# A change to a kernel

A Trainium2 kernel in raw Bass. Each change is traced through the code before it is run; then its result is given, and at the end why.

## The inputs

From the reference program:

~~~python
kernel_name = 'mk_gnn_ffn_d4_gnn_r16_ae2ca6'
~~~

The reference program's inputs, by name, type and shape:

~~~text
x: float32 [3125, 256]
src: int32 [100000]
dst: int32 [100000]
edge_attr_2: float32 [100000, 2]
edge_attr_3: float32 [100000, 3]
edge_weight: float32 [100000]
L0_gnn_W: float32 [256, 256]
L0_gnn_b: float32 [256]
L0_gnn_W1: float32 [256, 256]
L0_gnn_b1: float32 [256]
L0_gnn_W2: float32 [256, 256]
L0_gnn_b2: float32 [256]
L0_ffn_router_w: float32 [8, 256]
L0_ffn_w1: float32 [8, 256, 256]
L0_ffn_b1: float32 [8, 256]
L0_ffn_w2: float32 [8, 256, 256]
L0_ffn_b2: float32 [8, 256]
L1_gnn_W_forward: float32 [64, 256]
L1_gnn_W_reverse: float32 [64, 256]
L1_gnn_attn_forward: float32 [1, 4, 64]
L1_ffn_Wr: float32 [256, 8]
L1_ffn_br: float32 [8]
L1_ffn_ln_g: float32 [8, 256]
L1_ffn_ln_b: float32 [8, 256]
L1_ffn_W1: float32 [8, 256, 1024]
L1_ffn_b1: float32 [8, 1024]
L1_ffn_W2: float32 [8, 1024, 256]
L1_ffn_b2: float32 [8, 256]
L2_gnn_W: float32 [256, 256]
L2_gnn_a_src: float32 [8, 32]
L2_gnn_a_dst: float32 [8, 32]
L2_gnn_edge_W: float32 [256, 3]
L2_gnn_edge_b: float32 [256]
L2_gnn_bias: float32 [256]
L2_ffn_Wg: float32 [8, 256]
L2_ffn_bg: float32 [8]
L2_ffn_W1: float32 [8, 1024, 256]
L2_ffn_b1: float32 [8, 1024]
L2_ffn_W2: float32 [8, 256, 1024]
L2_ffn_b2: float32 [8, 256]
L3_gnn_W: float32 [3, 256, 256]
L3_gnn_b: float32 [3, 256]
L3_ffn_gate_w: float32 [256, 8]
L3_ffn_gate_b: float32 [8]
L3_ffn_w1: float32 [8, 256, 1024]
L3_ffn_b1: float32 [8, 1024]
L3_ffn_w2: float32 [8, 1024, 256]
L3_ffn_b2: float32 [8, 256]
~~~

## The kernel

This version passes the check below. Parts that the changes do not touch are left out, as marked.

~~~python
import math
from contextlib import ExitStack
import numpy as np
import concourse.bass as bass
from concourse import mybir
F32 = mybir.dt.float32
BF16 = mybir.dt.bfloat16
I32 = mybir.dt.int32
ALU = mybir.AluOpType
ACT = mybir.ActivationFunctionType
AX = mybir.AxisListType
P = 128
N = 3125
D = 256
KD = D // P
NB = -(-N // P)
NP = NB * P
E = 100000
EC = -(-E // P)
U = 16
NT = -(-((E + NB * (P - 1)) // P) // U) * U
LOOPS = NT // U
GROUP = 4
UP = 8
RW = 8
AW = D + 8
EXPERTS = 8
HEADS1, F1 = 4, 64
HEADS2, F2 = 8, 32
UN = 5
CT = 5
CH = CT * P
CHUNKS = NB // CT
HALF = CH // 2
BANK = (0, 1, 2, 3, 1)
CAPACITY = max(1, math.ceil(1.25 * N / EXPERTS))
# ... lines 37 to 42 stand in the diff
RB = {"L1": 304, "L2": 312, "L3": 320}
PARAMS = 328
class Phase:
    def __init__(self, nc, label):
        self.nc, self.label, self.stack, self.sems = nc, label, ExitStack(), []
    def sem(self, name):
        s = self.stack.enter_context(self.nc.semaphore(f"{self.label}_{name}"))
        self.sems.append(s)
        return s
# ... lines 52 to 57 left out
                def _(pool):
                    for s in self.sems:
                        pool.sem_clear(s)
        self.stack.close()
        return False
class Steps:
    def __init__(self, eng, sem):
        self.eng, self.sem, self.base, self.n = eng, sem, 0, 0
    def at(self, base):
        self.base, self.n = base, 0
    def then(self, ins):
        ins.then_inc(self.sem, 1)
        self.n += 1
        self.eng.wait_ge(self.sem, self.base + self.n)
def cols(t, start, count):
    return t[:, bass.ds(start, count)]
def view3(ap, b):
    return ap.rearrange("p (a b) -> p a b", b=b)
def spread(ap, shape):
    return ap.to_broadcast(shape)
def settle(pool, sem, count, S, scrap):
    pool.wait_ge(sem, count)
    pool.tensor_tensor(scrap, S.ones[:, 0:1], S.ones[:, 0:1], ALU.mult)
def place_records(pool, S, o, s_staged):
    full, width, rec, table, sloti = EC // UP * UP, o.width, o.rec, o.table, o.slots
    s_out, so_far = S.records_stored, list(S.stored_so_far)
    stage = S.T[:, 0:UP * width]
    slots = S.T[:, UP * RW:UP * RW + UP].bitcast(I32)
    scrap = S.T[:, 100:101]
    def group(k, g, n, sent, staged):
# ... lines 88 to 90 left out
        pool.tensor_copy(stage[:, g * GROUP * width:(g * GROUP + n) * width],
                         cols(rec, k * width, n * width)).then_inc(s_staged, 1)
        pool.tensor_copy(slots[:, g * GROUP:g * GROUP + n], cols(sloti, k, n)).then_inc(s_staged, 1)
# ... lines 94 to 114 left out
        self.name, self.ends, self.key, self.table, self.width, self.load = name, ends, key, table, width, load
        self.rec = rec
        self.slot, self.slots = area[:, 0:EC], area[:, EC:2 * EC].bitcast(I32)
        self.lanes, self.small = area[:, 2 * EC:3 * EC].bitcast(I32), area[:, 3 * EC:]
def rank_edges(nc, S, o, beside=None):
    A = S.A
# ... lines 121 to 123 left out
    ones = A[:, 4 * EC:5 * EC]
# ... lines 125 to 131 left out
    tiles = small[:, 64:64 + NB]
    incl = small[:, 96:96 + NB]
    base = small[:, 128:128 + NB]
# ... lines 135 to 143 left out
        s_dve, s_tot, s_cum = ph.sem("vector_step"), ph.sem("totals_ready"), ph.sem("prefix_ready")
# ... lines 145 to 147 left out
            def _(sp):
                sp.dma_start(endi, S.in_ends).then_inc(s_load, 16)
                sp.dma_start(o.rec, o.load).then_inc(s_load, 16)
                sp.wait_ge(s_pad, 1)
                half = NT // 2
                main = o.table[0:P * NT, :].rearrange("(p h t) w -> h p (t w)", p=P, h=2)
                for h in range(2):
                    sp.dma_start(main[h], pad).then_inc(s_fill, 16)
                sp.wait_ge(s_fill, 32)
            @block.gpsimd
            def _(pool):
                pool.iota(tiln.bitcast(I32), [[1, NT]], base=0, channel_multiplier=0).then_inc(s_iota, 1)
                if beside is not None:
                    place_records(pool, S, beside, s_staged)
# ... lines 162 to 230 left out
            def _(pe):
                pe.wait_ge(s_tot, NB)
                pe.matmul(S.ps[:, 0, 0:NB], S.before, tot, start=True, stop=True)
                pe.matmul(S.ps[:, 1, 0:NB], S.ones, tot, start=True, stop=True).then_inc(s_cum, 1)
# ... lines 235 to 241 left out
    rank_edges(nc, S, by_dst, beside=by_src)
    degrees(nc, S, beside=by_dst)
# ... lines 244 to 247 left out
            def _(sp):
                load_records(sp, S.rec_d, S.sorted_d, s_load)
# ... lines 250 to 255 left out
        s_tile, s_hot, s_mm, s_dve = (ph.sem(n) for n in ("tiles_spread", "one_hots_made", "tiles_multiplied", "vector_step"))
# ... lines 257 to 260 left out
            def _(sp):
                load_records(sp, S.rec_s, S.sorted_s, s_load)
            @block.gpsimd
            def _(pool):
                place_records(pool, S, beside, s_staged)
# ... lines 266 to 298 left out
            def _(act):
                act.wait_ge(s_deg, 1)
                act.activation(S.dinv, S.dinv, ACT.Sqrt).then_inc(s_root, 1)
                act.activation(S.out_norm, S.out_norm, ACT.Sqrt).then_inc(s_root, 1)
# ... lines 303 to 309 left out
                def tile(b, t, start, stop):
                    pe.wait_ge(s_hot, t + 1)
                    pe.matmul(S.ps[:, 2, 0:2 * NB], row[:, b, :], hit[:, b, :],
                              start=start, stop=stop).then_inc(s_mm, 1)
# ... lines 314 to 351 left out
    def take(count, width, dtype=F32):
        words = count * width * (2 if dtype == BF16 else 4) // 4
        v = region[:, at[0]:at[0] + words]
        at[0] += words
        assert at[0] <= region.shape[-1]
        if dtype != F32:
            v = v.bitcast(dtype)
        return v.rearrange("p (b n) -> p b n", b=count)
# ... lines 360 to 362 left out
def clear_accumulator(nc, S):
    with nc.Block() as block:
        @block.vector
        def _(dve):
            dve.memset(S.A, 0.0)
# ... lines 368 to 373 left out
        s_rows, gathered = S.rows_gathered, S.gathered
# ... lines 375 to 379 left out
            def _(pool):
                gather(pool, S, rec, width, S.rows256, G, IB, s_rows, s_mm, s_index)
# ... lines 382 to 398 left out
            def _(pe):
                pe.sem_inc(s_mm, U)
                with pe.Fori(0, LOOPS) as i:
                    for b in range(U):
                        pe.wait_ge(s_rows[b], gathered + i * 16 + 16)
                        pe.wait_ge(s_hot, i * U + b + 1)
                        pe.matmul(S.ps[:, b % 4, 0:D], hot[:, b % 4, :], G[:, b, :],
                                  start=True, stop=True).then_inc(s_mm, 1)
def score_edges(nc, S):
    take = buffers(S.T)
# ... lines 409 to 414 left out
        s_rows, gathered = S.rows_gathered, S.gathered
        S.gathered += LOOPS * 16
        s_index = ph.sem("indices_copied")
        s_done, s_dve = ph.sem("tiles_scored"), ph.sem("vector_step")
        with nc.Block() as block:
            @block.gpsimd
            def _(pool):
                pool.sem_inc(s_done, U)
                gather(pool, S, S.rec_d, RW, S.rows8, G, IB, s_rows, s_done, s_index)
# ... lines 424 to 438 left out
    top = S.T[:, 5 * NT:5 * NT + 4]
# ... lines 440 to 442 left out
        s_dve, s_top, s_all, s_neg, s_exp = (ph.sem(n) for n in ("vector_step", "partition_maxima", "maxima", "negated", "exponentials"))
# ... lines 444 to 458 left out
            def _(pool):
                pool.wait_ge(s_top, 1)
                pool.partition_all_reduce(allmax, top, P, S.RMAX).then_inc(s_all, 1)
            @block.scalar
            def _(act):
                act.wait_ge(s_neg, 1)
                for h in range(HEADS1):
                    act.activation(C3[:, :, h:h + 1], C3[:, :, h:h + 1], ACT.Exp, bias=neg[:, h:h + 1]).then_inc(s_exp, 1)
                act.wait_ge(s_exp, HEADS1)
def attend_edges(nc, S):
    clear_accumulator(nc, S)
    take = buffers(S.T)
# ... lines 471 to 474 left out
        s_rows, gathered = S.rows_gathered, S.gathered
# ... lines 476 to 481 left out
            def _(pool):
                gather(pool, S, rec, RW, S.rows128, G, IB, s_rows, s_msg, s_index)
            @block.scalar
            def _(act):
                with act.Fori(0, LOOPS) as i:
                    for b in range(U):
                        t = i * U + b
                        act.wait_ge(s_rows[b], gathered + i * 16 + 16)
                        act.wait_ge(s_mm, t + U - 7)
                        act.copy(R[:, b % 8, D:AW], cols(S.C, t * 8, 8))
                        act.activation(m0[:, b % 8, :], G[:, b, 0:F1], ACT.Copy,
                                       scale=word(rec, RW, t, 2)).then_inc(s_fwd, 1)
# ... lines 494 to 520 left out
            def _(pe):
                pe.sem_inc(s_mm, U)
                with pe.Fori(0, LOOPS) as i:
                    for b in range(U):
                        t = i * U + b
                        pe.wait_ge(s_ready, t + 1)
                        pe.matmul(S.ps[:, b % 4, 0:AW], hot[:, b % 8, :], R[:, b % 8, :],
                                  start=True, stop=True).then_inc(s_mm, 1)
def edge_logits(nc, S):
    take = buffers(S.T)
# ... lines 531 to 548 left out
    rec, C, M, ps = S.rec_d, S.C, S.M, S.ps
    with Phase(nc, "l2logits") as ph:
        s_rows, gathered = S.rows_gathered, S.gathered
        S.gathered += LOOPS * 16
        s_index = ph.sem("indices_copied")
        s_c, s_w, s_split, s_used = (ph.sem(n) for n in ("constants", "edge_weights", "weights_split", "maxima"))
        s_hot, s_att, s_tr, s_hotT = (ph.sem(n) for n in ("one_hot", "attributes", "transposed", "one_hot_T"))
        s_dst, s_enc, s_relu = (ph.sem(n) for n in ("dst_rows", "encoded", "encoded_relu"))
        s_prod, s_dots, s_sum, s_al = (ph.sem(n) for n in ("product", "dots", "dots_and_src", "logits"))
        s_alT, s_alTs, s_spread, s_tm, s_store = (ph.sem(n) for n in (
            "logits_T", "logits_T_copied", "logits_spread", "tile_maxima", "logits_stored"))
        with nc.Block() as block:
            @block.sync
            def _(sp):
                for q in range(6):
                    sp.dma_start(left[q * words:(q + 1) * words, :], S.in_edge_w).then_inc(s_w, 16)
                sp.dma_start(pick, S.in_pick).then_inc(s_w, 16)
                sp.wait_ge(s_w, 112)
            @block.gpsimd
            def _(pool):
                pool.sem_inc(s_sum, U)
                gather(pool, S, rec, RW, S.rows8, G, IB, s_rows, s_sum, s_index)
# ... lines 571 to 699 left out
        s_dve = ph.sem("vector_step")
# ... lines 701 to 715 left out
    take = buffers(S.T)
    G, IB = take(U, D), take(1, U)[:, 0, :].bitcast(I32)
    take = buffers(S.H)
# ... lines 719 to 721 left out
    rec, C, ps = S.rec_d, S.C, S.ps
    with Phase(nc, "l2attend") as ph:
        s_rows, gathered = S.rows_gathered, S.gathered
        S.gathered += LOOPS * 16
        s_index, s_c, s_half = ph.sem("indices_copied"), ph.sem("constants"), ph.sem("one_hot_bf16")
        s_hot, s_tr, s_hotT, s_m, s_z, s_ex, s_R, s_mm, s_acc = (ph.sem(n) for n in (
            "one_hot", "transposed", "one_hot_T", "maxima", "shifted", "exponentials", "rows_weighted",
            "tiles_multiplied", "tiles_added"))
        with nc.Block() as block:
            @block.gpsimd
            def _(pool):
                gather(pool, S, rec, RW, S.rows256, G, IB, s_rows, s_R, s_index)
# ... lines 734 to 765 left out
                def transposes(i, b):
                    t, j = i * U + b, b % 2
                    pe.wait_ge(s_half, t + 1)
                    pe.transpose(hotp(j), hotb[:, b % 4, :], idb).then_inc(s_tr, 1)
# ... lines 770 to 797 left out
def layer_stats(nc, S, label, again=False):
# ... lines 799 to 802 left out
        s_stat, s_dve, s_var, s_root = (ph.sem(n) for n in ("tile_stats", "vector_step", "variances", "roots"))
# ... lines 804 to 828 left out
            def _(act):
                for n in range(1 + again):
                    act.wait_ge(s_var, n + 1)
                    act.activation(S.inv2, tmp2, ACT.Sqrt).then_inc(s_root, 1)
def project(nc, S, label, scratch, prepare, prepare_steps, width, weights, finish, finish_steps,
            stores=(), keep=None, loads=(), out_width=AW):
    take = buffers(scratch)
    rows, rowsT, out = take(UN, D), take(UN, D), take(UN, out_width)
    ps = S.ps
    tr = lambda j: ps[:, j % 3, 0:D]
    pr = lambda j: ps[:, 3 + j, 0:width]
    with Phase(nc, label) as ph:
        s_load = ph.sem("weights_loaded")
        s_rows, s_tr, s_rowsT, s_prod, s_out, s_fin, s_prep = (ph.sem(n) for n in (
            "rows_ready", "transposed", "transposed_copied", "multiplied", "finished", "finish_step", "prepare_step"))
        s_kept = ph.sem("kept")
        s_store = [ph.sem(f"stored_{j}") for j in range(UN)]
        with nc.Block() as block:
# ... lines 847 to 883 left out
            def _(pe):
# ... lines 885 to 888 left out
                with pe.Fori(0, NB // UN) as i:
# ... lines 890 to 895 left out
                    for j in range(UN):
                        pe.wait_ge(s_rowsT, i * UN + j + UN + 1)
                        pe.wait_ge(s_out, i * UN + j + 1)
                        for k in range(KD):
                            last = pe.matmul(pr(j), rowsT[:, j, k * P:(k + 1) * P], weights[:, k, :],
# ... lines 901 to 903 left out
            def _(act):
                act.sem_inc(s_rowsT, UN)
                with act.Fori(0, NB // UN) as i:
                    for j in range(UN):
                        act.wait_ge(s_tr, i * UN + j + UN + 1)
# ... lines 909 to 913 left out
            def _(pool):
                if keep is not None:
                    pool.sem_inc(s_kept, UN)
                    k3 = keep.rearrange("p (k n) -> p k n", k=KD)
                    with pool.Fori(0, NB // UN) as i:
                        for j in range(UN):
                            pool.wait_ge(s_rowsT, i * UN + j + UN + 1)
                            pool.tensor_copy(k3[:, :, bass.ds((i * UN + j) * P, P)],
                                             rowsT[:, j, :].rearrange("p (k n) -> p k n", k=KD)).then_inc(s_kept, 1)
# ... lines 923 to 927 left out
def moe_prepare(nc, S, layer, residual=False):
# ... lines 929 to 931 left out
    bias = S.PRM[:, RB[layer]:RB[layer] + EXPERTS] if layer in RB else None
# ... lines 933 to 941 left out
    def finish(dve, t, product, out, step):
        if again:
            return dve.scalar_tensor_tensor(cols(S.logits, t * EXPERTS, EXPERTS), product, cols(S.inv2, t, 1), bias,
                                            ALU.mult, ALU.add)
        if bias is not None:
            return dve.tensor_tensor(cols(S.logits, t * EXPERTS, EXPERTS), product, bias, ALU.add)
        return dve.tensor_copy(cols(S.logits, t * EXPERTS, EXPERTS), product)
    project(nc, S, f"{layer}router", S.A, prepare, int(again or residual), EXPERTS, wr, finish, 0,
            keep=S.T, out_width=8)
def route(nc, S, layer):
    n = NB * EXPERTS
# ... lines 953 to 960 stand in the diff
        s_dve, s_exp, s_in, s_chosen, s_count = (ph.sem(x) for x in ("vector_step", "exponentials", "shifted", "chosen", "counts"))
        with nc.Block() as block:
            @block.vector
            def _(dve):
                st = Steps(dve, s_dve)
                op = lambda *a: st.then(dve.tensor_tensor(*a))
                st.then(dve.tensor_scalar(e3(rank), spread(S.iota[:, 0:EXPERTS].unsqueeze(1), [P, NB, EXPERTS]),
                                          -1.0, float(EXPERTS), ALU.mult, ALU.add))
                if layer == "L2":
                    st.then(dve.tensor_copy(prob, S.logits))
                else:
                    st.then(dve.tensor_reduce(m, e3(S.logits), AX.X, ALU.max))
                    dve.tensor_tensor(e3(work), e3(S.logits), wide(m), ALU.subtract).then_inc(s_in, 1)
                    dve.wait_ge(s_exp, 1)
# ... lines 975 to 980 stand in the diff
                    op(eq, eq, rank, ALU.mult)
                    st.then(dve.tensor_reduce(r, e3(eq), AX.X, ALU.max))
# ... lines 983 to 1007 stand in the diff
                    st.then(dve.tensor_scalar(s, v2, 1.0, None, ALU.add))
                    st.then(dve.reciprocal(v1, s))
                    op(v2, v2, v1, ALU.mult)
                else:
                    op(s, v1, v2, ALU.add)
                    if layer == "L0":
                        st.then(dve.tensor_scalar(s, s, 1e-12, None, ALU.max))
# ... lines 1015 to 1020 stand in the diff
            @block.scalar
            def _(act):
                act.wait_ge(s_in, 1) if layer in ("L0", "L1", "L2", "L3") else None
                if layer == "L2":
                    act.activation(v2, v2, ACT.Exp).then_inc(s_exp, 1)
                else:
# ... lines 1027 to 1036 stand in the diff
    W2 = [S.CW[:, 4096 + q * 2048:4096 + q * 2048 + MT * D].rearrange("p (k n) -> p k n", k=MT) for q in range(2)]
    hT = S.H[:, 0:MT * CH].rearrange("p (m n) -> p m n", m=MT)
    B2 = [S.H[:, 8 * CH + q * D:8 * CH + (q + 1) * D] for q in range(2)]
    yb = S.H[:, 8 * CH + 2 * D:8 * CH + 4 * D].rearrange("p (b n) -> p b n", b=2)
    scaled = layer == "L1"
    xe = S.A[:, 0:KD * CH].rearrange("p (k n) -> p k n", k=KD)
    x3 = S.T.rearrange("p (k n) -> p k n", k=KD)
    ps = S.ps
    per_expert = CHUNKS * CT
    with Phase(nc, f"{layer}experts") as ph:
        s_w = [ph.sem(f"weights_{q}") for q in range(2)]
        s_x, s_h, s_hT, s_y, s_yb, s_add = (ph.sem(x) for x in ("scaled_tokens", "hidden", "hidden_T", "outputs", "biased", "added"))
        with nc.Block() as block:
            @block.sync
            def _(sp):
                def load(e, q):
                    sp.dma_start(W1[q], w1[bass.ds(e * D, D), :].rearrange("(k p) n -> p k n", p=P)).then_inc(s_w[q], 16)
                    sp.dma_start(W2[q], w2[bass.ds(e * hidden, hidden), :].rearrange("(k p) n -> p k n", p=P)).then_inc(s_w[q], 16)
                    sp.dma_start(B2[q], b2[:, bass.ds(e * D, D)]).then_inc(s_w[q], 16)
                for q in range(2):
                    load(q, q)
                with sp.Fori(1, EXPERTS // 2) as pair:
                    for q in range(2):
                        sp.wait_ge(s_add, (pair * 2 + q - 1) * per_expert + 1)
                        load(pair * 2 + q, q)
            @block.tensor
            def _(pe):
                pe.sem_inc(s_h, 1)
                pe.sem_inc(s_y, 1)
                with pe.Fori(0, EXPERTS // 2) as pair:
                    for q in range(2):
                        with pe.Fori(0, CHUNKS) as c:
                            step = (pair * 2 + q) * CHUNKS + c
                            pe.wait_ge(s_w[q], pair * 48 + 48)
                            if scaled:
                                pe.wait_ge(s_x, step + 1)
                            for m in range(MT):
                                pe.wait_ge(s_hT, step * MT + m + 1)
                                for h in range(2):
                                    for k in range(KD):
                                        x = (xe[:, k, h * HALF:(h + 1) * HALF] if scaled
                                             else x3[:, k, bass.ds(c * CH + h * HALF, HALF)])
                                        last = pe.matmul(ps[:, 2 * (m % 2) + h, 0:HALF], W1[q][:, k, m * P:(m + 1) * P], x,
                                                         start=(k == 0), stop=(k == KD - 1))
                                last.then_inc(s_h, 1)
                            for n in range(CT):
                                if n == 0:
                                    pe.wait_ge(s_hT, step * MT + MT + 2)
                                pe.wait_ge(s_yb, step * CT + n + 1)
                                for m in range(MT):
                                    last = pe.matmul(ps[:, 4 + BANK[n], 0:D], hT[:, m, n * P:(n + 1) * P], W2[q][:, m, :],
                                                     start=(m == 0), stop=(m == MT - 1))
                                last.then_inc(s_y, 1)
            @block.scalar
            def _(act):
                act.sem_inc(s_hT, 2)
                with act.Fori(0, EXPERTS // 2) as pair:
                    for q in range(2):
                        with act.Fori(0, CHUNKS) as c:
                            step = (pair * 2 + q) * CHUNKS + c
                            act.wait_ge(s_y, step * CT + 1)
                            for m in range(MT):
                                act.wait_ge(s_h, step * MT + m + 2)
                                bias = cols(S.PRM, B1[layer] + (pair * 2 + q) * MT + m, 1)
                                act.activation(hT[:, m, :].rearrange("p (h n) -> p h n", h=2),
                                               ps[:, 2 * (m % 2):2 * (m % 2) + 2, 0:HALF], func,
                                               bias=bias).then_inc(s_hT, 1)
            @block.vector
            def _(dve):
                dve.sem_inc(s_yb, 2)
                dve.sem_inc(s_add, 1)
                with dve.Fori(0, EXPERTS // 2) as pair:
                    for q in range(2):
                        def scale(c):
                            for k in range(KD):
                                col = (pair * 2 + q) * KD + k
                                last = dve.tensor_scalar(xe[:, k, :], x3[:, k, bass.ds(c * CH, CH)],
                                                         cols(S.PRM, LN_G + col, 1), cols(S.PRM, LN_B + col, 1),
                                                         ALU.mult, ALU.add)
                            last.then_inc(s_x, 1)
                        with dve.Fori(0, CHUNKS) as c:
                            step = (pair * 2 + q) * CHUNKS + c
                            dve.wait_ge(s_w[q], pair * 48 + 48)
                            if scaled:
                                dve.wait_ge(s_h, step * MT + 1)
                                scale(c)
                            for n in range(CT):
                                t = step * CT + n
                                dve.wait_ge(s_y, t + 2)
                                dve.wait_ge(s_add, t + 1)
                                dve.tensor_tensor(yb[:, n % 2, :], ps[:, 4 + BANK[n], 0:D], B2[q], ALU.add).then_inc(s_yb, 1)
                                dve.wait_ge(s_yb, t + 3)
                                to = cols(target, (c * CT + n) * D, D)
                                dve.scalar_tensor_tensor(to, yb[:, n % 2, :],
                                                         cols(S.comb, (c * CT + n) * EXPERTS + pair * 2 + q, 1), to,
                                                         ALU.mult, ALU.add).then_inc(s_add, 1)
def build(nc, a, out):
# ... lines 1134 to 1139 stand in the diff
    S.rows128 = dram("node_rows_128", (NP, P))
    S.rows8 = dram("node_rows_8", (NP, 8))
    S.in_ends, S.raw_d, S.raw_s, S.in_edge_w, S.in_pick = a["ends"], a["records_d"], a["records_s"], a["edge_w"], a["pick"]
    with ExitStack() as ctx:
        def sb(name, width, dtype=F32, parts=P):
            return ctx.enter_context(nc.sbuf_tensor(name, [parts, width], dtype))[:, :]
        S.X, S.H, S.T = sb("X", NB * D), sb("H", NB * AW), sb("T", KD * NP)
# ... lines 1147 to 1152 stand in the diff
        S.logits, S.comb = sb("logits", NB * EXPERTS), sb("comb", NB * EXPERTS)
        (S.mean, S.rstd, S.rstd2, S.inv2, S.dinv, S.out_deg, S.out_norm, S.in_norm, S.both) = (
            sb(name, NB) for name in ("mean", "rstd", "rstd2", "inv2", "dinv", "out_deg", "out_norm", "in_norm", "both"))
        S.ps = ctx.enter_context(nc.psum_tensor("ps", [P, 8, 512], F32))[:, :, :]
# ... lines 1157 to 1180 stand in the diff
                st.then(dve.tensor_copy(S.iota, numbers))
                st.then(dve.tensor_copy(ownf, own))
                st.then(dve.tensor_scalar(S.ident, S.iota, ownf, None, ALU.is_equal))
                st.then(dve.tensor_scalar(S.before, S.iota, ownf, None, ALU.is_gt))
def chunked(w):
    return w.rearrange("(k p) n -> p k n", p=P)
def first_graph(nc, S, a):
    layer_stats(nc, S, "L0gstats")
# ... lines 1189 to 1209 left out
def added(S, bias):
# ... lines 1211 to 1214 left out
def fold_attention(nc, S, label, W, width, loads, pairs):
    with Phase(nc, label) as ph:
        s_load, s_mm, s_dve = ph.sem("loaded"), ph.sem("folded"), ph.sem("copied")
        with nc.Block() as block:
            @block.sync
            def _(sp):
                for dst, src in loads:
                    sp.dma_start(dst, src).then_inc(s_load, 16)
                sp.wait_ge(s_load, 16 * len(loads))
            @block.tensor
            def _(pe):
                pe.wait_ge(s_load, 16 * len(loads))
                for k in range(KD):
                    for left, right, at in pairs:
                        n = right[0].shape[-1]
                        for c, (l, r) in enumerate(zip(left, right)):
                            last = pe.matmul(S.ps[:, k, at:at + n], l[:, k * P:(k + 1) * P], r,
# ... lines 1232 to 1234 left out
            def _(dve):
                dve.wait_ge(s_mm, 1)
                first = min(at for _, _, at in pairs)
                dve.tensor_copy(W[:, :, first:width], S.ps[:, 0:KD, first:width]).then_inc(s_dve, 1)
                dve.wait_ge(s_dve, 1)
# ... lines 1240 to 1256 left out
        s_dve, s_count, s_root = ph.sem("vector_step"), ph.sem("counts"), ph.sem("roots")
        with nc.Block() as block:
            @block.scalar
            def _(act):
                act.wait_ge(s_count, 1)
                act.activation(S.in_norm, S.in_norm, ACT.Sqrt).then_inc(s_root, 1)
            @block.vector
            def _(dve):
                st = Steps(dve, s_dve)
                count = view3(S.A, AW)[:, :, D + HEADS1:D + HEADS1 + 1].rearrange("p t a -> p (t a)")
                dve.tensor_scalar(S.in_norm, count, 1.0, None, ALU.max).then_inc(s_count, 1)
                dve.wait_ge(s_root, 1)
                st.then(dve.reciprocal(S.in_norm, S.in_norm))
def normalise_heads(nc, S, label, heads, guard, bias=None):
# ... lines 1271 to 1274 left out
        s_dve, s_load = ph.sem("vector_step"), ph.sem("bias_loaded")
        with nc.Block() as block:
            @block.sync
            def _(sp):
                if bias is not None:
                    sp.dma_start(brow, bias).then_inc(s_load, 16)
                    sp.wait_ge(s_load, 16)
# ... lines 1282 to 1314 left out
def fourth_graph(nc, S, a):
    layer_stats(nc, S, "L3gstats")
    with Phase(nc, "L3in") as ph:
        s_dve, s_rows, s_store = ph.sem("vector_step"), ph.sem("rows"), ph.sem("stored")
        with nc.Block() as block:
            @block.vector
            def _(dve):
                Steps(dve, s_dve).then(dve.tensor_tensor(S.both, S.rstd, S.out_norm, ALU.mult))
                with dve.Fori(0, NB) as t:
                    dve.tensor_scalar(cols(S.H, t * D, D), cols(S.X, t * D, D), cols(S.mean, t, 1), cols(S.both, t, 1),
                                      ALU.subtract, ALU.mult).then_inc(s_rows, 1)
            @block.sync
            def _(sp):
                sp.wait_ge(s_rows, NB)
                sp.dma_start(S.rows256.rearrange("(t p) n -> p t n", p=P), view3(S.H[:, 0:NB * D], D)).then_inc(s_store, 16)
                sp.wait_ge(s_store, 16)
# ... lines 1331 to 1337 left out
    for hop in range(3):
        aggregate(nc, S, f"L3edges{hop}", S.rec_d, RW, S.ends_d, False)
        last = hop == 2
# ... lines 1341 to 1343 left out
def finish(nc, S, out):
    Y = S.A[:, 0:NB * D]
    odd, fills = S.H[:, 0:NB * D], S.T[:, 0:4]
    with Phase(nc, "finish") as ph:
        s_dve, s_out = ph.sem("vector_step"), ph.sem("stored")
        s_done = ph.sem("nodes_ready")
        with nc.Block() as block:
            @block.vector
            def _(dve):
# ... lines 1353 to 1359 left out
                dve.tensor_tensor(S.X, S.X, Y, ALU.add).then_inc(s_done, 1)
            @block.sync
            def _(sp):
                sp.wait_ge(s_done, 1)
                full = N // P
                sp.dma_start(out[0:full * P, :].rearrange("(t p) n -> p t n", p=P),
                             view3(S.X, D)[:, 0:full, :]).then_inc(s_out, 16)
                rest = N - full * P
                sp.dma_start(out[full * P:N, :], S.X[0:rest, full * D:(full + 1) * D]).then_inc(s_out, 16)
                sp.wait_ge(s_out, 32)
def program(nc, S, a, out):
    start(nc, S, a)
    prepare_edges(nc, S)
    first_graph(nc, S, a)
    moe_prepare(nc, S, "L0", residual=True)
    route(nc, S, "L0")
    experts(nc, S, "L0", D, ACT.Gelu, a["L0_w1"], a["L0_w2"], a["L0_b2"], S.X)
# ... lines 1377 to 1392 stand in the diff
    rows_on_all = lambda x: np.ascontiguousarray(np.broadcast_to(np.reshape(x, (1, -1)), (P, np.size(x))))
    x = np.zeros((NP, D), np.float32)
    x[:N] = f32("x")
    a = {"x": x.reshape(NB, P, D).transpose(1, 0, 2).reshape(P, NB * D)}
    ends = np.full((2, P * EC), NB * P, np.int32)
    ends[0, :E], ends[1, :E] = np.asarray(v["src"]), np.asarray(v["dst"])
    a["ends"] = ends.reshape(2, P, EC).transpose(1, 0, 2).reshape(P, 2 * EC)
    rd = np.zeros((P * EC, RW), np.float32)
    rd[:E, 2:4], rd[:E, 4:7], rd[:, 7] = f32("edge_attr_2"), f32("edge_attr_3"), 1.0
# ... lines 1402 to 1426 left out
    for n in range(4):
        w1, w2 = f32(f"L{n}_ffn_{'W1' if n in (1, 2) else 'w1'}"), f32(f"L{n}_ffn_{'W2' if n in (1, 2) else 'w2'}")
        if n == 2:
            w1, w2 = w1.transpose(0, 2, 1), w2.transpose(0, 2, 1)
# ... lines 1431 to 1442 left out
~~~

## The check

Each version is built for the chip and then run in the instruction-level simulator with its race detector on. The run must end, and the outputs must be finite and agree with the reference within bounds. A version can fail by a data race, a semaphore race, a deadlock, NaN or inf, wrong values, a read of memory that it has not written, or a refusal by the build. The simulator fills memory that was never written with NaN and refuses most reads of bytes that still belong to an earlier tile. The race detector takes semaphore waits and drains, with what follows from them, as order. Queue order serves between TensorE's matmuls and transposes, except in the row-tile case below; on another engine it does not order a compute instruction's write after an earlier compute instruction's read, whatever the distance. It also counts as data races, when nothing orders them, two engines on one PSUM bank and 32-partition quadrant, reads included; two matmuls from different row tiles of one tiling mode into one bank and quadrant; and two Pool instructions in which different Q7 cores both read or both write the same 16 partitions, the cores being counted from each operand's start partition. A wait on an engine's compute instruction covers its earlier compute instructions. Most reads of SBUF or PSUM bytes last written under another tensor's name are refused, padding included.

## Change 1, to the kernel above

~~~diff
--- before.py
+++ after.py
@@ -37,6 +37,10 @@
 BIG = 1.0e30
 FLT_MAX = 3.4028234663852886e38
 EPS = 1e-5
+TOK = 512
+SUB = TOK // P
+CHOICES = {"L1": 2, "L2": 2, "L3": 1}
+TILES = {layer: (top * NP + EXPERTS * (TOK - 1)) // TOK for layer, top in CHOICES.items()}
 ROUTER = {"L0": 0, "L1": 16, "L2": 32, "L3": 48}
 B1 = {"L0": 64, "L1": 80, "L2": 144, "L3": 208}
 LN_G, LN_B = 272, 288
@@ -953,8 +957,11 @@
     take = buffers(S.H)
     flat = lambda: take(1, n)[:, 0, :]
     small = lambda: take(1, NB)[:, 0, :]
-    prob, eq, first, second, work, rank = (flat() for _ in range(6))
+    prob, eq, first, second, work, rank, members, kept = (flat() for _ in range(8))
     m, s, v1, v2, r = (small() for _ in range(5))
+    tiles = TILES.get(layer, 0)
+    count, upto, owner = take(1, EXPERTS)[:, 0, :], take(1, EXPERTS)[:, 0, :], take(1, 32)[:, 0, 0:tiles]
+    counti = take(1, EXPERTS)[:, 0, :].bitcast(I32)
     e3 = lambda ap: view3(ap, EXPERTS)
     wide = lambda ap: spread(ap.unsqueeze(2), [P, NB, EXPERTS])
     with Phase(nc, f"{layer}route") as ph:
@@ -975,6 +982,37 @@
                     st.then(dve.tensor_reduce(s, e3(prob), AX.X, ALU.add))
                     st.then(dve.reciprocal(s, s))
                     op(e3(prob), e3(prob), wide(s), ALU.mult)
+                place, total, incl = members, rank, eq
+                def places():
+                    dve.sem_inc(s_chosen, 1)
+                    dve.wait_ge(s_count, 1)
+                    st.then(dve.tensor_copy(place, S.ps[:, 0, 0:n]))
+                    st.then(dve.tensor_copy(total, S.ps[:, 1, 0:n]))
+                    st.then(dve.memset(m, 1.0))
+                    for e in range(EXPERTS):
+                        col = lambda ap: e3(ap)[:, :, e:e + 1].rearrange("p t a -> p (t a)")
+                        dve.tensor_tensor_scan(col(incl), m, col(total), 0.0, ALU.mult, ALU.add).then_inc(s_dve, 1)
+                        st.n += 1
+                    dve.wait_ge(s_dve, st.base + st.n)
+                    op(total, incl, total, ALU.subtract)
+                    op(place, place, total, ALU.add)
+                    st.then(dve.tensor_scalar(count, incl[:, n - EXPERTS:n], float(TOK - 1), None, ALU.add))
+                    st.then(dve.tensor_copy(counti, count))
+                    st.then(dve.tensor_scalar(counti, counti, TOK.bit_length() - 1, None, ALU.arith_shift_right))
+                    st.then(dve.tensor_copy(count, counti))
+                    st.then(dve.tensor_tensor_scan(upto, m[:, 0:EXPERTS], count, 0.0, ALU.mult, ALU.add))
+                    st.then(dve.memset(owner, 0.0))
+                    for e in range(EXPERTS - 1):
+                        st.then(dve.scalar_tensor_tensor(owner, S.iota[:, 0:tiles], upto[:, e:e + 1], owner,
+                                                         ALU.is_ge, ALU.add))
+                    st.then(dve.tensor_copy(S.owners[:, 0:tiles], owner[0:1, :]))
+                    op(count, upto, count, ALU.subtract)
+                    st.then(dve.tensor_scalar(count, count, float(TOK), None, ALU.mult))
+                def rows(c, onehot):
+                    op(e3(total), e3(place), spread(count.unsqueeze(1), [P, NB, EXPERTS]), ALU.add)
+                    op(total, total, onehot, ALU.mult)
+                    st.then(dve.tensor_reduce(r, e3(total), AX.X, ALU.add))
+                    st.then(dve.tensor_copy(S.slots[:, c * NB:(c + 1) * NB], r))
                 def choose(source, value, onehot):
                     st.then(dve.tensor_reduce(value, e3(source), AX.X, ALU.max))
                     op(e3(eq), e3(source), wide(value), ALU.is_equal)
@@ -983,25 +1021,21 @@
                     op(e3(onehot), e3(eq), wide(r), ALU.is_equal)
                 choose(prob, v1, first)
                 if layer == "L3":
-                    dve.sem_inc(s_chosen, 1)
-                    dve.wait_ge(s_count, 1)
-                    before, total, incl = work, second, eq
-                    st.then(dve.tensor_copy(before, S.ps[:, 0, 0:n]))
-                    st.then(dve.tensor_copy(total, S.ps[:, 1, 0:n]))
-                    st.then(dve.memset(m, 1.0))
-                    for e in range(EXPERTS):
-                        col = lambda ap: e3(ap)[:, :, e:e + 1].rearrange("p t a -> p (t a)")
-                        dve.tensor_tensor_scan(col(incl), m, col(total), 0.0, ALU.mult, ALU.add).then_inc(s_dve, 1)
-                        st.n += 1
-                    dve.wait_ge(s_dve, st.base + st.n)
-                    op(incl, incl, total, ALU.subtract)
-                    op(before, before, incl, ALU.add)
-                    st.then(dve.tensor_scalar(before, before, float(CAPACITY), None, ALU.is_lt))
-                    op(first, first, before, ALU.mult)
-                    op(S.comb, first, prob, ALU.mult)
+                    st.then(dve.tensor_copy(members, first))
+                    places()
+                    st.then(dve.tensor_scalar(kept, place, float(CAPACITY), None, ALU.is_lt))
+                    op(kept, kept, first, ALU.mult)
+                    st.then(dve.tensor_reduce(s, e3(kept), AX.X, ALU.add))
+                    op(S.weights[:, 0:NB], v1, s, ALU.mult)
+                    rows(0, first)
                     return
                 st.then(dve.scalar_tensor_tensor(work, first, -BIG, prob, ALU.mult, ALU.add))
                 choose(work, v2, second)
+                if layer != "L0":
+                    op(members, first, second, ALU.add)
+                    places()
+                    rows(0, first)
+                    rows(1, second)
                 if layer == "L2":
                     dve.tensor_tensor(v2, v2, v1, ALU.subtract).then_inc(s_in, 1)
                     dve.wait_ge(s_exp, 1)
@@ -1015,6 +1049,10 @@
                     st.then(dve.reciprocal(s, s))
                     op(v1, v1, s, ALU.mult)
                     op(v2, v2, s, ALU.mult)
+                if layer != "L0":
+                    st.then(dve.tensor_copy(S.weights[:, 0:NB], v1))
+                    st.then(dve.tensor_copy(S.weights[:, NB:2 * NB], v2))
+                    return
                 op(e3(first), e3(first), wide(v1), ALU.mult)
                 op(e3(second), e3(second), wide(v2), ALU.mult)
                 op(S.comb, first, second, ALU.add)
@@ -1027,10 +1065,183 @@
                     act.activation(prob, work, ACT.Exp).then_inc(s_exp, 1)
             @block.tensor
             def _(pe):
-                if layer == "L3":
+                if layer != "L0":
                     pe.wait_ge(s_chosen, 1)
-                    pe.matmul(S.ps[:, 0, 0:n], S.before, first, start=True, stop=True)
-                    pe.matmul(S.ps[:, 1, 0:n], S.ones, first, start=True, stop=True).then_inc(s_count, 1)
+                    pe.matmul(S.ps[:, 0, 0:n], S.before, members, start=True, stop=True)
+                    pe.matmul(S.ps[:, 1, 0:n], S.ones, members, start=True, stop=True).then_inc(s_count, 1)
+def place_tokens(nc, S, layer):
+    with Phase(nc, f"{layer}tokens") as ph:
+        s_rows, s_step = ph.sem("rows_normalised"), ph.sem("once_normalised")
+        with nc.Block() as block:
+            @block.vector
+            def _(dve):
+                with dve.Fori(0, NB) as t:
+                    rows = cols(S.T, t * D, D)
+                    last = dve.tensor_scalar(rows, cols(S.X, t * D, D), cols(S.mean, t, 1), cols(S.rstd, t, 1),
+                                             ALU.subtract, ALU.mult)
+                    if layer == "L1":
+                        last.then_inc(s_step, 1)
+                        dve.wait_ge(s_step, t + 1)
+                        last = dve.tensor_scalar(rows, rows, cols(S.rstd2, t, 1), None, ALU.mult)
+                    last.then_inc(s_rows, 1)
+            @block.gpsimd
+            def _(pool):
+                settle(pool, s_rows, NB, S, S.scrap)
+                move_tokens(pool, S, layer, lambda c, t, index, sem: pool.indirect_dma_start(
+                    S.tokens, index, S.T[:, t * D:(t + 1) * D], None).then_inc(sem, 16))
+                for b, sem in enumerate(S.tokens_moved[0:CHOICES[layer] * UN]):
+                    pool.wait_ge(sem, S.moved[b])
+def move_tokens(pool, S, layer, move):
+    for t in range(NB):
+        for c in range(CHOICES[layer]):
+            b = c * UN + t % UN
+            index = bass.IndirectOffsetOnAxis(ap=S.slots[:, c * NB + t:c * NB + t + 1], axis=0)
+            move(c, t, index, S.tokens_moved[b])
+            S.moved[b] += 16
+def combine_tokens(nc, S, layer, target):
+    Y = [S.T, S.CW]
+    base = list(S.moved)
+    with Phase(nc, f"{layer}combine") as ph:
+        s_add = ph.sem("added")
+        with nc.Block() as block:
+            @block.gpsimd
+            def _(pool):
+                move_tokens(pool, S, layer, lambda c, t, index, sem: pool.indirect_dma_start(
+                    Y[c][:, t * D:(t + 1) * D], None, S.outputs, index).then_inc(sem, 16))
+            @block.vector
+            def _(dve):
+                with dve.Fori(0, NB // UN) as i:
+                    for j in range(UN):
+                        t = i * UN + j
+                        to = cols(target, t * D, D)
+                        for c in range(CHOICES[layer]):
+                            b = c * UN + j
+                            dve.wait_ge(S.tokens_moved[b], base[b] + i * 16 + 16)
+                            y, w = cols(Y[c], t * D, D), cols(S.weights, c * NB + t, 1)
+                            if layer == "L3":
+                                dve.tensor_scalar(to, y, w, None, ALU.mult)
+                                continue
+                            if c == 1:
+                                dve.wait_ge(s_add, t + 1)
+                            last = dve.scalar_tensor_tensor(to, y, w, to, ALU.mult, ALU.add)
+                            if c == 0:
+                                last.then_inc(s_add, 1)
+def owner(nc, S, eng, g):
+    return nc.s_assert_within(eng.value_load(S.owners[0:1, bass.ds(g, 1)]), 0, EXPERTS - 1,
+                              skip_runtime_bounds_check_because="it is a sum of EXPERTS - 1 comparisons")
+def dispatched_experts(nc, S, layer, hidden, func, w1, w2, b2):
+    MT, tiles = hidden // P, TILES[layer]
+    assert tiles % 2 == 0
+    W1 = [S.CW[:, q * 2048:q * 2048 + KD * hidden].rearrange("p (k n) -> p k n", k=KD) for q in range(2)]
+    W2 = [S.CW[:, 4096 + q * 2048:4096 + q * 2048 + MT * D].rearrange("p (k n) -> p k n", k=MT) for q in range(2)]
+    hT = S.H[:, 0:MT * TOK].rearrange("p (m n) -> p m n", m=MT)
+    B2 = [S.H[:, MT * TOK + q * D:MT * TOK + (q + 1) * D] for q in range(2)]
+    X = [S.T[:, q * SUB * D:(q + 1) * SUB * D] for q in range(2)]
+    xT = S.T[:, 2 * SUB * D:2 * SUB * D + KD * TOK].rearrange("p (k n) -> p k n", k=KD)
+    Y = [S.A[:, q * SUB * D:(q + 1) * SUB * D] for q in range(2)]
+    ps = S.ps
+    rows = lambda table, g: table[bass.ds(g * TOK, TOK), :].rearrange("(p n) d -> p (n d)", p=P)
+    with Phase(nc, f"{layer}tiles") as ph:
+        s_w = [ph.sem(f"weights_and_tokens_{q}") for q in range(2)]
+        s_store = [ph.sem(f"outputs_stored_{q}") for q in range(2)]
+        s_tr, s_xT, s_h, s_hT, s_y, s_yb = (ph.sem(x) for x in (
+            "tokens_transposed", "tokens_T", "hidden", "hidden_T", "outputs", "biased"))
+        with nc.Block() as block:
+            @block.sync
+            def _(sp):
+                def load(g, q):
+                    e = owner(nc, S, sp, g)
+                    sp.dma_start(X[q], rows(S.tokens, g)).then_inc(s_w[q], 16)
+                    sp.dma_start(W1[q], w1[bass.ds(e * D, D), :].rearrange("(k p) n -> p k n", p=P)).then_inc(s_w[q], 16)
+                    sp.dma_start(W2[q], w2[bass.ds(e * hidden, hidden), :].rearrange("(k p) n -> p k n", p=P)).then_inc(s_w[q], 16)
+                    sp.dma_start(B2[q], b2[:, bass.ds(e * D, D)]).then_inc(s_w[q], 16)
+                for q in range(2):
+                    sp.sem_inc(s_store[q], 16)
+                    load(q, q)
+                with sp.Fori(1, tiles // 2) as i:
+                    for q in range(2):
+                        sp.wait_ge(s_yb, (i * 2 + q) * SUB)
+                        sp.dma_start(rows(S.outputs, i * 2 + q - 2), Y[q]).then_inc(s_store[q], 16)
+                        load(i * 2 + q, q)
+                for q in range(2):
+                    sp.wait_ge(s_yb, (tiles + q) * SUB)
+                    sp.dma_start(rows(S.outputs, tiles - 2 + q), Y[q]).then_inc(s_store[q], 16)
+                for q in range(2):
+                    sp.wait_ge(s_store[q], 16 + 16 * (tiles // 2))
+            @block.tensor
+            def _(pe):
+                pe.sem_inc(s_y, 1)
+                def transposes(i, q):
+                    pe.wait_ge(s_w[q], i * 64 + 64)
+                    for k in range(KD):
+                        for n in range(SUB):
+                            last = pe.transpose(ps[:, 6 + k, n * P:(n + 1) * P], X[q][:, n * D + k * P:n * D + (k + 1) * P], S.ident)
+                    last.then_inc(s_tr, 1)
+                def tile(i, q, final):
+                    g = i * 2 + q
+                    pe.wait_ge(s_xT, g + 1)
+                    for m in range(MT):
+                        pe.wait_ge(s_hT, g * MT + m + 1)
+                        for k in range(KD):
+                            last = pe.matmul(ps[:, m % 2, :], W1[q][:, k, m * P:(m + 1) * P], xT[:, k, :],
+                                             start=(k == 0), stop=(k == KD - 1))
+                        last.then_inc(s_h, 1)
+                    if not final:
+                        transposes(i + q, 1 - q)
+                    pe.wait_ge(s_hT, g * MT + MT + 2)
+                    for n in range(SUB):
+                        pe.wait_ge(s_yb, g * SUB + n + 1)
+                        for m in range(MT):
+                            last = pe.matmul(ps[:, 2 + n, 0:D], hT[:, m, n * P:(n + 1) * P], W2[q][:, m, :],
+                                             start=(m == 0), stop=(m == MT - 1))
+                        last.then_inc(s_y, 1)
+                transposes(0, 0)
+                with pe.Fori(0, tiles // 2 - 1) as i:
+                    tile(i, 0, False)
+                    tile(i, 1, False)
+                tile(tiles // 2 - 1, 0, False)
+                tile(tiles // 2 - 1, 1, True)
+            @block.scalar
+            def _(act):
+                act.sem_inc(s_hT, 2)
+                with act.Fori(0, tiles // 2) as i:
+                    for q in range(2):
+                        g = i * 2 + q
+                        e = owner(nc, S, act, g)
+                        act.wait_ge(s_y, g * SUB + 1)
+                        for m in range(MT):
+                            act.wait_ge(s_h, g * MT + m + 1)
+                            act.activation(hT[:, m, :], ps[:, m % 2, :], func,
+                                           bias=cols(S.PRM, B1[layer] + e * MT + m, 1)).then_inc(s_hT, 1)
+            @block.vector
+            def _(dve):
+                dve.sem_inc(s_yb, SUB)
+                def tokens(g):
+                    if layer == "L1":
+                        e = owner(nc, S, dve, g)
+                    dve.wait_ge(s_tr, g + 1)
+                    for k in range(KD):
+                        if layer == "L1":
+                            last = dve.tensor_scalar(xT[:, k, :], ps[:, 6 + k, :], cols(S.PRM, LN_G + e * KD + k, 1),
+                                                     cols(S.PRM, LN_B + e * KD + k, 1), ALU.mult, ALU.add)
+                        else:
+                            last = dve.tensor_copy(xT[:, k, :], ps[:, 6 + k, :])
+                    last.then_inc(s_xT, 1)
+                def tile(i, q, final):
+                    g = i * 2 + q
+                    if not final:
+                        tokens(g + 1)
+                    dve.wait_ge(s_w[q], i * 64 + 64)
+                    dve.wait_ge(s_store[q], i * 16 + 16)
+                    for n in range(SUB):
+                        dve.wait_ge(s_y, g * SUB + n + 2)
+                        dve.tensor_tensor(Y[q][:, n * D:(n + 1) * D], ps[:, 2 + n, 0:D], B2[q], ALU.add).then_inc(s_yb, 1)
+                tokens(0)
+                with dve.Fori(0, tiles // 2 - 1) as i:
+                    tile(i, 0, False)
+                    tile(i, 1, False)
+                tile(tiles // 2 - 1, 0, False)
+                tile(tiles // 2 - 1, 1, True)
 def experts(nc, S, layer, hidden, func, w1, w2, b2, target):
     MT = hidden // P
     W1 = [S.CW[:, q * 2048:q * 2048 + KD * hidden].rearrange("p (k n) -> p k n", k=KD) for q in range(2)]
@@ -1134,6 +1345,7 @@
     dram = lambda name, shape: nc.dram_tensor(name, shape, F32).ap()
     class S:
         RMAX = bass.bass_isa.ReduceOp.max
+    S.tokens, S.outputs = dram("tokens", (TOK * max(TILES.values()), D)), dram("outputs", (TOK * max(TILES.values()), D))
     S.sorted_d = dram("edges_by_destination", (P * NT + EC, RW))
     S.sorted_s = dram("edges_by_source", (P * NT + EC, 4))
     S.rows256 = dram("node_rows_256", (NP, D))
@@ -1147,6 +1359,7 @@
         S.A, S.CW, S.rec_d = sb("A", NB * AW), sb("CW", 8192), sb("rec_d", NT * RW)
         S.rec_s, S.C = S.CW[:, 0:NT * 4], S.CW[:, 0:NT * 8]
         S.ends_d, S.ends_s = sb("ends_d", NT, I32, 1), sb("ends_s", NT, I32, 1)
+        S.slots, S.weights, S.owners = sb("slots", 2 * NB, I32), sb("weights", 2 * NB), sb("owners", 32, I32, 1)
         S.scrap, S.Mb = sb("scrap", 1), sb("Mb", 3 * NB * HEADS2, BF16)
         S.PRM, S.M = sb("PRM", PARAMS), sb("M", NB * HEADS2)
         S.iota, S.ident, S.before, S.ones = sb("iota", P), sb("ident", P), sb("before", P), sb("ones", P)
@@ -1157,24 +1370,33 @@
         S.rows_gathered = [ctx.enter_context(nc.semaphore(f"rows_gathered_{b}")) for b in range(U)]
         S.gathered, S.stored_so_far = 0, [0] * UP
         S.records_stored = [ctx.enter_context(nc.semaphore(f"records_stored_{b}")) for b in range(UP)]
+        S.tokens_moved = [ctx.enter_context(nc.semaphore(f"tokens_moved_{b}")) for b in range(2 * UN)]
+        S.moved = [0] * (2 * UN)
         program(nc, S, a, out)
 def start(nc, S, a):
     numbers, own = S.A[:, 0:P].bitcast(I32), S.A[:, P:P + 1].bitcast(I32)
     ownf = S.A[:, P + 1:P + 2]
     with Phase(nc, "start") as ph:
+        s_zero, s_zeros = ph.sem("zeros_made"), ph.sem("zeros_stored")
         s_load, s_iota, s_dve = ph.sem("loaded"), ph.sem("numbers"), ph.sem("vector_step")
         with nc.Block() as block:
             @block.sync
             def _(sp):
                 sp.dma_start(S.X, a["x"]).then_inc(s_load, 16)
                 sp.dma_start(S.PRM, a["params"]).then_inc(s_load, 16)
+                sp.wait_ge(s_zero, 1)
+                table = S.tokens.rearrange("(h p n) d -> h p (n d)", h=4, p=P)
+                for h in range(4):
+                    sp.dma_start(table[h], S.T[:, 0:TOK * max(TILES.values()) // (4 * P) * D]).then_inc(s_zeros, 16)
                 sp.wait_ge(s_load, 32)
+                sp.wait_ge(s_zeros, 64)
             @block.gpsimd
             def _(pool):
                 pool.iota(numbers, [[1, P]], base=0, channel_multiplier=0).then_inc(s_iota, 1)
                 pool.iota(own, [[0, 1]], base=0, channel_multiplier=1).then_inc(s_iota, 1)
             @block.vector
             def _(dve):
+                dve.memset(S.T, 0.0).then_inc(s_zero, 1)
                 dve.wait_ge(s_iota, 2)
                 st = Steps(dve, s_dve)
                 st.then(dve.memset(S.ones, 1.0))
@@ -1377,16 +1599,21 @@
     second_graph(nc, S, a)
     moe_prepare(nc, S, "L1")
     route(nc, S, "L1")
-    experts(nc, S, "L1", 4 * D, ACT.Gelu, a["L1_w1"], a["L1_w2"], a["L1_b2"], S.X)
+    place_tokens(nc, S, "L1")
+    dispatched_experts(nc, S, "L1", 4 * D, ACT.Gelu, a["L1_w1"], a["L1_w2"], a["L1_b2"])
+    combine_tokens(nc, S, "L1", S.X)
     third_graph(nc, S, a)
     moe_prepare(nc, S, "L2")
     route(nc, S, "L2")
-    experts(nc, S, "L2", 4 * D, ACT.Relu, a["L2_w1"], a["L2_w2"], a["L2_b2"], S.X)
+    place_tokens(nc, S, "L2")
+    dispatched_experts(nc, S, "L2", 4 * D, ACT.Relu, a["L2_w1"], a["L2_w2"], a["L2_b2"])
+    combine_tokens(nc, S, "L2", S.X)
     fourth_graph(nc, S, a)
     moe_prepare(nc, S, "L3")
     route(nc, S, "L3")
-    clear_accumulator(nc, S)
-    experts(nc, S, "L3", 4 * D, ACT.Relu, a["L3_w1"], a["L3_w2"], a["L3_b2"], S.A[:, 0:NB * D])
+    place_tokens(nc, S, "L3")
+    dispatched_experts(nc, S, "L3", 4 * D, ACT.Relu, a["L3_w1"], a["L3_w2"], a["L3_b2"])
+    combine_tokens(nc, S, "L3", S.A[:, 0:NB * D])
     finish(nc, S, out)
 def layout(v):
     f32 = lambda name: np.asarray(v[name], np.float32)
~~~

### Trace

1. The hunks in order.
   - Constants: `TOK`=512, `SUB`=4, `CHOICES`, `TILES`.
   - `route` scratch in `S.H`: `members`, `kept`, `count`, `upto`, `owner`, `counti`.
   - `places`/`rows`: banks 0 and 1, `S.owners`, `S.slots`; `s_chosen`, `s_count`.
   - The L3 branch and the L1/L2 calls, then the `S.weights` copies; the router matmuls read `members`.
   - New functions: `place_tokens`, `move_tokens`, `combine_tokens`, `owner`, `dispatched_experts` (all eight banks).
   - `build`: DRAM `tokens`/`outputs`, SBUF `slots`, `weights`, `owners`, ten `tokens_moved` semaphores.
   - `start`: zeroing of `S.tokens`. `program`: the new calls; the L3 `clear_accumulator` goes.

2. Sizes. NB=25, NP=3200. L1/L2: (6400+4088)//512=20 tiles; L3: (3200+4088)//512=14. Both are even. `S.tokens` has 10240 rows. The zeroing view has n=20, so 20*256=5120 words of `S.T`'s 6400, and four stores cover every row. `s_zero` comes from the memset, and `s_zeros` is awaited at its total, 64. New SBUF is 132 words per partition, small growth.

3. Do the slots come out right? `S.before` is `iota > own`, so the first matmul counts lower partitions in a column; the second gives column totals. `incl` is scanned per expert, `total` becomes the exclusive prefix, and `place` is the rank. `count` becomes ceil(count/512) through +511 and a shift of 9. `upto` is its inclusive scan, and `owner` sums `iota >= upto[e]` for seven experts, hence 0 to 7. Start tile times 512 plus rank gives distinct rows, within 20 tiles. `place` overwrites `members` only after `s_count`, and `rank` and `eq` are overwritten after the last `choose`. The eight scans go to disjoint columns, with a wait on all. For L0, `owner` is an empty slice never used; whether taking it is accepted does not show on the page. The values stand.

4. Does `place_tokens` order its scatter? Vector makes rows 0 to 24, each incrementing `s_rows`; for L1 a wait `s_step >= t + 1` stands between the two writes. Pool waits for 25. Each `tokens_moved[b]` takes five scatters, 80 in total, and the only wait is for `S.moved[b]`, the full sum. Only all increments together can meet that. The slots were written in the previous phase. Closed by the closing `pool.wait_ge(sem, S.moved[b])` loop.

5. `dispatched_experts`, loads. `s_w[q]` takes 64 per load; the next load follows `s_yb >= (i*2+q)*4`. With the initial 4, tile g-2 leaves 4+4(g-1)=4g, exactly the threshold. By then PE has read X, W1 and W2 of g-2, and Vector has read B2, so one load's increments at a time stand on `s_w[q]`. Stores: `s_store[q]` starts at 16, the Vector wait is i*16+16, and one store is outstanding per half. At the end each half waits for 16+160=176 with 20 tiles.

6. `dispatched_experts`, PSUM. Hidden uses banks 0 and 1; for tile 0, m=0 and m=1 pass on the initial 2 and m=2 needs `s_hT`=3, the first activation. Outputs use banks 2 to 5: PE needs `s_yb` 4g+n+1, satisfied at g=0 by the 4, at g=1 by tile 0's add n. Vector needs `s_y` 4g+n+2 with an initial 1. Transposes use banks 6 and 7: those for g+1 follow `s_xT >= g+1`, so Vector has read the previous ones, and their `s_tr` comes after the hidden matmuls that read `xT`. The last tile skips both sides. No cycle: PE issues the next transposes before waiting for the outputs, and Vector consumes those before it needs `s_y`.

7. Row layout. `(p n) d` puts row 4p+n at partition p, chunk n; transposes, output matmuls and the store use the same n. `X` and `xT` fill 3072 words of `S.T`, `Y` 2048 of `S.A`, and `hT` plus `B2` 4608 of `S.H` at MT=8. They do not overlap.

8. `combine_tokens`. `move_tokens` issues every gather on Pool with nothing between them: t=0..24 for both choices, `b = c*5 + t%5`. Vector waits `S.tokens_moved[b] >= base[b] + i*16 + 16`. For L1, base is 80. Semaphore 0 receives the gathers of t=0, 5, 10, 15 and 20. Trip i=0, j=0 waits for 96, middle trip i=2 for 128, last trip i=4 for 160. Can increments other than those of t=0 bring it to 96?

9. The gathers of t=0 and t=5 are both outstanding, since Pool has no wait on `s_add` or any semaphore in this block. The Trainium skill's DMA page says a DMA's 16 is counted by SDMA engines finishing independently, and that with two in flight on one semaphore a wait for the first's total can pass on the second's early increments, the data still stale. Fifteen engines may finish t=0 while one of them has already finished its share of t=5; the count reads 96 with part of `Y[0][:, 0:256]` not landed. Does issue on one queue close it? The same page says nothing orders DMAs across the 16 engines. Five semaphores separate neighbours, not t from t+5. Only the last trip's 160 is unambiguous. The earlier edge gathers hand Pool a consumption semaphore (`s_mm`, `s_done`); this call hands none.

10. The remainder of combine. For the second choice Vector waits `s_add >= t + 1` before reading `to` again. L3 writes all 6400 columns of `S.A` that `finish` reads, so the dropped clear loses nothing. The router weights are written in `route` before use.

11. Weighing. Every other new access met a closing wait. The wait in combine for trips 0 to 3 can be met by increments of different gathers in L1, the first layer to use it; a stale read would follow from the same fault. The forecast is a semaphore race on `tokens_moved`, with a pass left only if the simulator takes one queue's gathers as completing in order.

Verdict before the run: it fails with a semaphore race (chance of passing: 18 in 100).

### Result

The version failed with a semaphore race.

~~~text
SemaphoreRace: DVE (I-23386) waits for semaphore $124 tokens_moved_0 >= 96, which can be met by Pool (I-8751) (incremented it to 96) and also by Pool (I-8781) (incremented it to 112): on hardware the wait may pass after either.
~~~

## Trying a fix

Steps 8 and 9 found it: DVE I-23386 is the first-trip wait on tokens_moved_0 for 96, base 80 plus 16; Pool I-8751 fits the gather of t=0, and I-8781, reaching 112, that of t=5. Pool must see each count complete before reusing its semaphore.

~~~diff
--- before.py
+++ after.py
@@ -1097,4 +1097,5 @@
             b = c * UN + t % UN
             index = bass.IndirectOffsetOnAxis(ap=S.slots[:, c * NB + t:c * NB + t + 1], axis=0)
+            pool.wait_ge(S.tokens_moved[b], S.moved[b])
             move(c, t, index, S.tokens_moved[b])
             S.moved[b] += 16
~~~

Before t=5, Pool waits for 96, so the increment to 112 is ordered after those that Vector counted; the same holds for all ten semaphores and for the scatters. The awaited totals come only from earlier DMAs, and Pool waits for nothing of Vector's, so no cycle forms. A first-use wait for 0 passes at once. The main risk is a value fault in L2, L3 or `finish` that the race hid. Chance of passing: 85 in 100.

The patched version passed the check.

The run confirms that ordering each reuse of a `tokens_moved` semaphore removes the race; the patched version was not run on a chip. The patch cures the fault but adds more order than needed: it also holds the scatters of `place_tokens`, whose closing waits already took the full totals. It gives up having more than one transfer in flight per semaphore. The same wait at the gathers of `combine_tokens` alone would leave the scatters free. One statement of the try is too broad: in `place_tokens` Pool does wait for Vector's `s_rows`, through `settle`. Vector waits there for nothing of Pool's, so it remains true that no cycle forms.

## Why change 1 failed

The deciding rule comes from the message: it is a race when the count that a wait awaits can be met by one transfer's increment and also by a later transfer's, because the later increment is ordered neither after the wait nor after the increments that the wait counted. The Trainium skill's DMA page reports stale data measured on trn2 with two DMAs sharing a semaphore, so a chip could be harmed too; this kernel was not run on one. Before the change, `experts` gathered no rows, and its weight loads after the first two were held back by `sp.wait_ge(s_add, ...)`.

The trace in hindsight. The forecast was right, and by the real cause. Steps 8 and 9 decided it, and their thresholds hold on a recount. The doubt in step 3 about the empty `owner` slice in L0 is settled: the build accepted it, since the failing version reached the simulator. The pass that step 11 left open, with one queue's gathers taken as ordered, did not occur. The patched version keeps the same slots, tile loop and zeroing and passed, which agrees with steps 2, 3 and 5 to 7, though no run tested those parts alone. No second fault was named.

To carry over. When several DMAs in flight share a semaphore, check every wait for a partial count. It is safe when each increment that it does not count is ordered after the wait, or after the increments that it counted. A wait of the issuing engine before the next DMA, for the consumer's progress or for the earlier DMA's full count, gives such an order. A wait for the total of all increments leaves none uncounted.
